# Linear layers moved to split float32r products, with h1T single-buffered and the TensorE, ScalarE and VectorE programs reordered

A Trainium2 kernel in raw Bass, reviewed for correctness before it was run.

## The reference

~~~python
import numpy as np
import jax
import jax.numpy as jnp
def _softmax(x, axis=-1):
    return jax.nn.softmax(x, axis=axis)
def _gelu(x):
    return jax.nn.gelu(x, approximate=True)
def _silu(x):
    return jax.nn.silu(x)
def _sigmoid(x):
    return jax.nn.sigmoid(x)
def _layernorm(x, axis=-1, eps=1e-05):
    m = jnp.mean(x, axis=axis, keepdims=True)
    v = jnp.var(x, axis=axis, keepdims=True)
    return (x - m) / jnp.sqrt(v + eps)
def _scatter_add(tgt, idx, src, axis=0):
    return tgt.at[idx].add(src)
def _segment_sum(src, seg, n):
    return jax.ops.segment_sum(src, seg, n)
kernel_name = 'mk_adj_preln_d1_adj_r2_8334d9'
def setup_inputs(seed: int=0):
    np.random.seed(seed)
    _w = jnp.asarray
    def _rec_inputs():
        import jax
        import jax.numpy as jnp
        _gk = jax.random.key(seed)
        x = -0.0005207 + 1.001 * jax.random.normal(jax.random.fold_in(_gk, 1), (16, 512, 128), jnp.float32)
        _a = jax.random.bernoulli(jax.random.fold_in(_gk, 2), 0.0078125, (16, 512, 512))
        _a = jnp.logical_or(_a, jnp.swapaxes(_a, -1, -2))
        _a = jnp.logical_or(_a, jnp.eye(512, dtype=bool))
        adj = _a.astype(jnp.int32)
        return (x, adj)
    x, adj = _rec_inputs()
    def _L0_gnn_setup():
        import jax, jax.numpy as jnp
        import numpy as np
        BS, N, D, R = (16, 256, 128, 2)
        key = jax.random.key(seed)
        ks = jax.random.split(key, 9)
        s = 1.0 / np.sqrt(D)
        return {'encoded_spans': jax.random.normal(ks[0], (BS, N, D), dtype=jnp.float32), 'w_rel1': jax.random.normal(ks[1], (R, D, D), dtype=jnp.float32) * s, 'w_root1': jax.random.normal(ks[2], (D, D), dtype=jnp.float32) * s, 'b1': jnp.zeros((D,), dtype=jnp.float32), 'w_rel2': jax.random.normal(ks[3], (R, D, D), dtype=jnp.float32) * s, 'w_root2': jax.random.normal(ks[4], (D, D), dtype=jnp.float32) * s, 'b2': jnp.zeros((D,), dtype=jnp.float32), 'aug_adj': jax.random.randint(ks[5], (BS, N, N), 0, 16, dtype=jnp.int64), 'punct_graph': jax.random.randint(ks[6], (BS, N, N), 0, 16, dtype=jnp.int64)}
    _L0_gnn_all = _L0_gnn_setup()
    _L0_gnn_in = {k: v for k, v in _L0_gnn_all.items() if k in ('w_rel1', 'w_root1', 'b1', 'w_rel2', 'w_root2', 'b2')}
    del _L0_gnn_all
    return {'x': x, 'adj': adj, 'L0_gnn_w_rel1': _L0_gnn_in['w_rel1'], 'L0_gnn_w_root1': _L0_gnn_in['w_root1'], 'L0_gnn_b1': _L0_gnn_in['b1'], 'L0_gnn_w_rel2': _L0_gnn_in['w_rel2'], 'L0_gnn_w_root2': _L0_gnn_in['w_root2'], 'L0_gnn_b2': _L0_gnn_in['b2']}
def reference(x, adj, L0_gnn_w_rel1, L0_gnn_w_root1, L0_gnn_b1, L0_gnn_w_rel2, L0_gnn_w_root2, L0_gnn_b2):
    import jax
    import jax.numpy as jnp
    def _L0_gnn_ref(encoded_spans, w_rel1, w_root1, b1, w_rel2, w_root2, b2, aug_adj, punct_graph):
        import jax, jax.numpy as jnp
        import numpy as np
        BS, N, D, R = (16, 256, 128, 2)
        mask_punct = (punct_graph == 1) & (aug_adj != 1)
        mask_aug = aug_adj == 1
        masks = jnp.stack([mask_punct, mask_aug]).astype(encoded_spans.dtype)
        deg = jnp.maximum(masks.sum(axis=2), 1.0)[..., None]
        def conv(x, w_rel, w_root, b):
            out = jnp.einsum('bnd,de->bne', x, w_root) + b
            for r in range(R):
                agg = jnp.einsum('bij,bid->bjd', masks[r], x) / deg[r]
                out = out + jnp.einsum('bjd,de->bje', agg, w_rel[r])
            return out
        h = jax.nn.elu(conv(encoded_spans, w_rel1, w_root1, b1))
        h = jax.nn.elu(conv(h, w_rel2, w_root2, b2))
        return h
    h = jnp.maximum(_layernorm(x, axis=-1), 0.0)
    x = x + _L0_gnn_ref(h, L0_gnn_w_rel1, L0_gnn_w_root1, L0_gnn_b1, L0_gnn_w_rel2, L0_gnn_w_root2, L0_gnn_b2, adj, adj)
    return x
_drawn_inputs = setup_inputs
def setup_inputs(seed=0):
    import zlib
    import numpy as np
    out = dict(_drawn_inputs(seed))
    spreads = {'L0_gnn_b1': (0.0, 0.1), 'L0_gnn_b2': (0.0, 0.1)}
    factors = {}
    for name, (base, spread) in spreads.items():
        noise = np.random.default_rng([zlib.crc32(name.encode()), seed]).standard_normal(out[name].shape)
        drawn = base * np.exp(spread * noise) if base else spread * noise
        out[name] = jnp.asarray(drawn.astype(out[name].dtype))
    for name, factor in factors.items():
        out[name] = (out[name] * factor).astype(out[name].dtype)
    return out
~~~

## The kernel before

This version passed the check below.

~~~python
from contextlib import ExitStack
import concourse.bass as bass
from concourse import mybir
F32 = mybir.dt.float32
F32R = mybir.dt.float32r
BF16 = mybir.dt.bfloat16
I32 = mybir.dt.int32
ALU = mybir.AluOpType
ACT = mybir.ActivationFunctionType
P = 128
EPS = 1e-5
UNROLL = 2
class Batch:
    def __init__(self, step0, pairs, offset):
        self.value = step0 + offset
        self.parity = offset % 2
        self.earlier = pairs + offset // 2
def graph_block_kernel(nc, x, adj, w_rel1, w_root1, b1, w_rel2, w_root2, b2, out):
    BATCHES, N, D = x.shape
    K = N // P
    HALF = K // 2
    FIRST, LAST = -2, BATCHES + 1
    assert D == P and N == K * P and K % 2 == 0 and BATCHES % 2 == 0
    LOOP_FIRST = 2
    PAIRS = (BATCHES - 2 - LOOP_FIRST) // UNROLL
    x_rows = x.rearrange("b (k p) d -> b p k d", p=P)
    adj_rows = adj.rearrange("b (k p) j -> b p k j", p=P)
    out_rows = out.rearrange("b (k p) d -> b p k d", p=P)
    with ExitStack() as ctx:
        def sb(name, shape, dt):
            return ctx.enter_context(nc.sbuf_tensor(name, shape, dt))
        def psum(name, shape, dt):
            return ctx.enter_context(nc.psum_tensor(name, shape, dt))
        def sem(name):
            return ctx.enter_context(nc.semaphore(name))
        x_all = sb("x_all", [P, BATCHES * K, D], F32)
        adj_in = [sb(f"adj_in{i}", [P, K, N], I32) for i in range(2)]
        mask = [sb(f"mask{i}", [P, K, N], F32R) for i in range(2)]
        w_root = [sb(f"w_root_l{i}", [P, D], F32) for i in range(2)]
        w_rel = [sb(f"w_rel_l{i}", [P, D], F32) for i in range(2)]
        w_rel_empty = [sb(f"w_rel_empty_l{i}", [P, D], F32) for i in range(2)]
        bias_in = sb("bias_in", [P, 2], F32)
        bias = sb("bias", [P, 2], F32)
        zeros = sb("zeros", [P, 1], F32)
        ones = sb("ones", [P, 1], BF16)
        ident = sb("ident", [P, P], F32)
        minus_half = sb("minus_half", [P, K], F32)
        minus_one = sb("minus_one", [P, K], F32)
        eps = sb("eps", [P, K], F32)
        block_stats = sb("block_stats", [P, K, 6], F32)
        mean_var = sb("mean_var", [P, K, 2], F32)
        var_eps = sb("var_eps", [P, K], F32)
        neg_mean = sb("neg_mean", [P, K], F32)
        rstd = sb("rstd", [P, K], F32)
        shift = sb("shift", [P, K], F32)
        h0 = sb("h0", [P, K, D], F32)
        h0_hi = sb("h0_hi", [P, K, D], F32R)
        h0_lo = sb("h0_lo", [P, K, D], F32R)
        h0T = sb("h0T", [P, N], F32)
        h1_hi = sb("h1_hi", [P, K, D], F32R)
        h1_lo = sb("h1_lo", [P, K, D], F32R)
        h1T = [sb(f"h1T{i}", [P, N], F32) for i in range(2)]
        h2T = sb("h2T", [P, N], F32)
        expT = [sb(f"expT_l{i}", [P, N], F32) for i in range(2)]
        nT = [sb(f"nT_l{i}", [P, N], F32) for i in range(2)]
        deg = sb("deg", [P, K], F32)
        rdeg = sb("rdeg", [P, K], F32)
        rdeg_row = [sb(f"rdeg_row{i}", [P, N], F32) for i in range(2)]
        out_sb = [sb(f"out_sb{i}", [P, K, D], F32) for i in range(2)]
        agg_ps = [psum(f"agg_ps_l{i}", [P, N], F32) for i in range(2)]
        v_ps = [psum(f"v_ps_l{i}", [P, N], F32) for i in range(2)]
        h0T_ps = psum("h0T_ps", [P, N], F32)
        h1_ps = psum("h1_ps", [P, K, D], F32)
        h2_ps = psum("h2_ps", [P, K, D], F32)
        deg_ps = psum("deg_ps", [P, N], F32)
        x_loaded = [sem(f"x_loaded{i}") for i in range(2)]
        adj_loaded = [sem(f"adj_loaded{i}") for i in range(2)]
        out_stored = [sem(f"out_stored{i}") for i in range(2)]
        weights_loaded = sem("weights_loaded")
        constants_set = sem("constants_set")
        rstd_prep = sem("rstd_prep")
        rstd_done = sem("rstd_done")
        h0_lo_done = sem("h0_lo_done")
        h0_done = sem("h0_done")
        h0_hi_done = sem("h0_hi_done")
        h0T_done = sem("h0T_done")
        h1_hi_done = sem("h1_hi_done")
        rdeg_row_done = sem("rdeg_row_done")
        exp_done = [sem(f"exp_done_l{i}") for i in range(2)]
        mask_done = sem("mask_done")
        block_stats_done = sem("block_stats_done")
        stats_done = sem("stats_done")
        deg_done = sem("deg_done")
        rdeg_done = sem("rdeg_done")
        n_done = [sem(f"n_done_l{i}") for i in range(2)]
        expm1_done = [sem(f"expm1_done_l{i}") for i in range(2)]
        h_done = [sem(f"h_done_l{i}") for i in range(2)]
        h1_lo_done = sem("h1_lo_done")
        bias_done = sem("bias_done")
        out_done = sem("out_done")
        empty_relation_done = sem("empty_relation_done")
        agg_done = [sem(f"agg_done_l{i}") for i in range(2)]
        mask_half_used = sem("mask_half_used")
        linear_done = [sem(f"linear_done_l{i}") for i in range(2)]
        deg_summed = sem("deg_summed")
        h0_transposed = sem("h0_transposed")
        h1_transposed = sem("h1_transposed")
        h2_transposed = sem("h2_transposed")
        rdeg_spread = sem("rdeg_spread")
        def exists(batch):
            return not isinstance(batch.value, int) or 0 <= batch.value < BATCHES
        def wait(eng, semaphore, count):
            if not isinstance(count, int) or count > 0:
                eng.wait_ge(semaphore, count)
        def run_steps(eng, step):
            def peeled(s):
                step(lambda k: Batch(s - s % 2, (s - s % 2) // 2, s % 2 + k))
            for s in range(FIRST, LOOP_FIRST):
                peeled(s)
            with eng.Fori(0, PAIRS) as pair:
                for u in range(UNROLL):
                    step(lambda k, u=u: Batch(2 * pair, pair, LOOP_FIRST + u + k))
            for s in range(LOOP_FIRST + UNROLL * PAIRS, LAST + 1):
                peeled(s)
        def x_block(b, k):
            return x_all[:, bass.ds(b.value * K + k, 1), :]
        block = ctx.enter_context(nc.Block())
        @block.sync
        def _(sp):
            def load_x(b):
                wait(sp, stats_done, b.value - 1)
                sp.dma_start(x_all[:, bass.ds(b.value * K, K), :], x_rows[bass.ds(b.value, 1), :, :, :].rearrange("b p k d -> p (b k) d")
                             ).then_inc(x_loaded[b.parity], 16)
            def load_adj(b):
                wait(sp, mask_done, b.value - 1)
                sp.dma_start(adj_in[b.parity][:], adj_rows[bass.ds(b.value, 1), :, :, :].rearrange("b p k j -> p (b k) j")
                             ).then_inc(adj_loaded[b.parity], 16)
            def store(b):
                wait(sp, out_done, b.value + 1)
                sp.dma_start(out_rows[bass.ds(b.value, 1), :, :, :].rearrange("b p k d -> p (b k) d"), out_sb[b.parity][:]
                             ).then_inc(out_stored[b.parity], 16)
            def step(at):
                if exists(at(2)):
                    load_x(at(2))
                    load_adj(at(2))
                if exists(at(-2)):
                    store(at(-2))
            run_steps(sp, step)
            for stored in out_stored:
                sp.wait_ge(stored, 16 * BATCHES // 2)
        @block.tensor
        def _(pe):
            def bias_with_empty_relation():
                pe.wait_ge(constants_set, 1)
                pe.wait_ge(weights_loaded, 16 * 8)
                for layer in range(2):
                    mm = nc.tensor.matmul(deg_ps[:, layer:layer + 1], w_rel_empty[layer][:], zeros[:],
                                          start=True, stop=True)
                mm.then_inc(empty_relation_done, 1)
            def aggregate(layer, b, h_hi, h_lo):
                wait(pe, n_done[layer], b.value)
                for k in range(K):
                    nc.tensor.matmul(agg_ps[layer][:], h_hi[:, k, :], mask[b.parity][:, k, :],
                                     start=(k == 0), stop=False)
                    mm = nc.tensor.matmul(agg_ps[layer][:], h_lo[:, k, :], mask[b.parity][:, k, :],
                                          start=False, stop=(k == K - 1))
                    if layer == 1 and k == HALF - 1:
                        mm.then_inc(mask_half_used, 1)
                mm.then_inc(agg_done[layer], 1)
            def linear(layer, b, hT):
                wait(pe, h_done[layer], b.value)
                nc.tensor.matmul(v_ps[layer][:], w_root[layer][:], hT[:], start=True, stop=False)
                pe.wait_ge(n_done[layer], b.value + 1)
                nc.tensor.matmul(v_ps[layer][:], w_rel[layer][:], nT[layer][:], start=False, stop=True
                                 ).then_inc(linear_done[layer], 1)
            def layer1(b):
                pe.wait_ge(h0_hi_done, b.value + 1)
                pe.wait_ge(h0_lo_done, b.value + 1)
                aggregate(0, b, h0_hi, h0_lo)
            def layer2(b):
                pe.wait_ge(h1_hi_done, b.value + 1)
                pe.wait_ge(h1_lo_done, b.value + 1)
                aggregate(1, b, h1_hi, h1_lo)
            def sum_degrees(b):
                pe.wait_ge(mask_done, b.value + 1)
                pe.wait_ge(bias_done, 1)
                wait(pe, rdeg_row_done, b.value)
                halves = mask[b.parity][:].bitcast(BF16).rearrange("p k (j t) -> p k j t", t=2)
                for j in range(K):
                    for k in range(K):
                        mm = nc.tensor.matmul(deg_ps[:, j:j + 1], halves[:, k, j * P:(j + 1) * P, 1], ones[:],
                                              start=(k == 0), stop=(k == K - 1))
                mm.then_inc(deg_summed, 1)
            def spread_rdeg(b):
                pe.wait_ge(rdeg_done, b.value + 1)
                for j in range(K):
                    mm = nc.tensor.transpose(deg_ps[:, j * P:(j + 1) * P],
                                             rdeg[:, j:j + 1].to_broadcast([P, P]), ident[:])
                mm.then_inc(rdeg_spread, 1)
            def transpose_h0(b):
                pe.wait_ge(h0_done, b.value + 1)
                wait(pe, h0T_done, b.value)
                for k in range(K):
                    mm = nc.tensor.transpose(h0T_ps[:, k * P:(k + 1) * P], h0[:, k, :], ident[:])
                mm.then_inc(h0_transposed, 1)
            def transpose_h1(b):
                pe.wait_ge(h_done[0], b.value + 1)
                wait(pe, h1_lo_done, b.value)
                for k in range(K):
                    mm = nc.tensor.transpose(h1_ps[:, k, :], h1T[b.parity][:, k * P:(k + 1) * P], ident[:])
                mm.then_inc(h1_transposed, 1)
            def transpose_h2(b):
                pe.wait_ge(h_done[1], b.value + 1)
                wait(pe, out_done, b.value)
                for k in range(K):
                    mm = nc.tensor.transpose(h2_ps[:, k, :], h2T[:, k * P:(k + 1) * P], ident[:])
                mm.then_inc(h2_transposed, 1)
            def step(at):
                if exists(at(0)):
                    layer1(at(0))
                if exists(at(-2)):
                    transpose_h2(at(-2))
                if exists(at(-1)):
                    layer2(at(-1))
                if exists(at(0)):
                    pe.wait_ge(h0T_done, at(0).value + 1)
                    linear(0, at(0), h0T)
                if exists(at(-1)):
                    linear(1, at(-1), h1T[at(-1).parity])
                if exists(at(1)):
                    sum_degrees(at(1))
                    transpose_h0(at(1))
                if exists(at(0)):
                    transpose_h1(at(0))
                if exists(at(1)):
                    spread_rdeg(at(1))
            bias_with_empty_relation()
            run_steps(pe, step)
        @block.scalar
        def _(act):
            for layer, (rel, root, b) in enumerate(((w_rel1, w_root1, b1), (w_rel2, w_root2, b2))):
                act.dma_start(w_rel_empty[layer][:], rel[0]).then_inc(weights_loaded, 16)
                act.dma_start(w_rel[layer][:], rel[1]).then_inc(weights_loaded, 16)
                act.dma_start(w_root[layer][:], root).then_inc(weights_loaded, 16)
                act.dma_start(bias_in[:, layer:layer + 1], b.rearrange("(p a) -> p a", a=1)
                              ).then_inc(weights_loaded, 16)
            def round_h1(b):
                act.wait_ge(h1_transposed, b.value + 1)
                wait(act, agg_done[1], b.value)
                nc.scalar.activation(h1_hi[:], h1_ps[:], ACT.Copy).then_inc(h1_hi_done, 1)
            def copy_rdeg(b):
                act.wait_ge(rdeg_spread, b.value + 1)
                wait(act, n_done[1], b.value - 1)
                nc.scalar.activation(rdeg_row[b.parity][:], deg_ps[:], ACT.Copy).then_inc(rdeg_row_done, 1)
            def normalise(b):
                act.wait_ge(rstd_done, b.value + 1)
                wait(act, h0_transposed, b.value)
                wait(act, h0_lo_done, b.value)
                for k in range(K):
                    a = nc.scalar.activation(h0[:, k:k + 1, :], x_block(b, k), ACT.Relu,
                                             bias=shift[:, k:k + 1], scale=rstd[:, k:k + 1])
                a.then_inc(h0_done, 1)
                act.wait_ge(h0_done, b.value + 1)
                wait(act, agg_done[0], b.value)
                nc.scalar.activation(h0_hi[:], h0[:], ACT.Copy).then_inc(h0_hi_done, 1)
            def copy_h0T(b):
                act.wait_ge(h0_transposed, b.value + 1)
                wait(act, linear_done[0], b.value)
                nc.scalar.activation(h0T[:], h0T_ps[:], ACT.Copy).then_inc(h0T_done, 1)
            def exp(layer, b):
                act.wait_ge(linear_done[layer], b.value + 1)
                wait(act, h_done[layer], b.value)
                nc.scalar.activation(expT[layer][:], v_ps[layer][:], ACT.Exp, bias=bias[:, layer:layer + 1]
                                     ).then_inc(exp_done[layer], 1)
            def step(at):
                if exists(at(-1)):
                    round_h1(at(-1))
                if exists(at(0)):
                    copy_rdeg(at(0))
                if exists(at(1)):
                    normalise(at(1))
                if exists(at(0)):
                    exp(0, at(0))
                if exists(at(-1)):
                    exp(1, at(-1))
                if exists(at(1)):
                    copy_h0T(at(1))
            act.wait_ge(bias_done, 1)
            run_steps(act, step)
        @block.vector
        def _(dve):
            def add_bias():
                dve.wait_ge(empty_relation_done, 1)
                dve.wait_ge(weights_loaded, 16 * 8)
                nc.vector.tensor_tensor(bias[:], deg_ps[:, 0:2], bias_in[:], ALU.add).then_inc(bias_done, 1)
            def rest_h1(b):
                dve.wait_ge(h1_hi_done, b.value + 1)
                wait(dve, agg_done[1], b.value)
                nc.vector.tensor_tensor(h1_lo[:], h1_ps[:], h1_hi[:].bitcast(F32), ALU.subtract
                                        ).then_inc(h1_lo_done, 1)
            def divide_by_degree(layer, b):
                dve.wait_ge(agg_done[layer], b.value + 1)
                dve.wait_ge(rdeg_row_done, b.value + 1)
                wait(dve, linear_done[layer], b.value)
                nc.vector.tensor_tensor(nT[layer][:], agg_ps[layer][:], rdeg_row[b.parity][:], ALU.mult
                                        ).then_inc(n_done[layer], 1)
            def make_mask(b, half):
                ks = slice(half * HALF, (half + 1) * HALF)
                if half == 0:
                    dve.wait_ge(adj_loaded[b.parity], 16 * (b.earlier + 1))
                    wait(dve, mask_half_used, b.value - 1)
                else:
                    wait(dve, agg_done[1], b.value - 1)
                ts = nc.vector.tensor_scalar(mask[b.parity][:, ks, :], adj_in[b.parity][:, ks, :],
                                             1.0, None, ALU.is_equal)
                if half == 1:
                    ts.then_inc(mask_done, 1)
            def statistics(b):
                dve.wait_ge(x_loaded[b.parity], 16 * (b.earlier + 1))
                wait(dve, stats_done, b.value)
                for k in range(K):
                    bn = nc.vector.bn_stats(block_stats[:, k, :], x_block(b, k))
                bn.then_inc(block_stats_done, 1)
            def await_statistics(b):
                dve.wait_ge(block_stats_done, b.value + 1)
                wait(dve, rstd_done, b.value)
            def mean_and_variance(b):
                for k in range(K):
                    bn = nc.vector.bn_aggr(mean_var[:, k, :], block_stats[:, k, :])
                bn.then_inc(stats_done, 1)
            def expm1(layer, b):
                dve.wait_ge(exp_done[layer], b.value + 1)
                nc.vector.tensor_scalar(expT[layer][:], expT[layer][:], -1.0, 0.0, ALU.add, ALU.min
                                        ).then_inc(expm1_done[layer], 1)
            def elu(layer, b, hT):
                dve.wait_ge(expm1_done[layer], b.value + 1)
                if layer == 0:
                    wait(dve, linear_done[1], b.value - 1)
                else:
                    wait(dve, h2_transposed, b.value)
                nc.vector.scalar_tensor_tensor(hT[:], v_ps[layer][:], bias[:, layer:layer + 1],
                                               expT[layer][:], ALU.add, ALU.max).then_inc(h_done[layer], 1)
            def reciprocal_degree(b):
                dve.wait_ge(deg_summed, b.value + 1)
                nc.vector.tensor_scalar(deg[:], deg_ps[:, 0:K], 1.0, None, ALU.max).then_inc(deg_done, 1)
                dve.wait_ge(deg_done, b.value + 1)
                wait(dve, rdeg_spread, b.value)
                nc.vector.reciprocal(rdeg[:], deg[:]).then_inc(rdeg_done, 1)
            def add_x(b):
                dve.wait_ge(h2_transposed, b.value + 1)
                wait(dve, out_stored[b.parity], 16 * b.earlier)
                nc.vector.tensor_tensor(out_sb[b.parity][:], h2_ps[:], x_all[:, bass.ds(b.value * K, K), :],
                                        ALU.add).then_inc(out_done, 1)
            def step(at):
                if exists(at(-1)):
                    rest_h1(at(-1))
                if exists(at(0)):
                    divide_by_degree(0, at(0))
                if exists(at(-2)):
                    add_x(at(-2))
                if exists(at(1)):
                    make_mask(at(1), 0)
                if exists(at(2)):
                    statistics(at(2))
                if exists(at(-1)):
                    divide_by_degree(1, at(-1))
                if exists(at(2)):
                    await_statistics(at(2))
                if exists(at(1)):
                    make_mask(at(1), 1)
                if exists(at(2)):
                    mean_and_variance(at(2))
                if exists(at(0)):
                    expm1(0, at(0))
                    elu(0, at(0), h1T[at(0).parity])
                if exists(at(1)):
                    reciprocal_degree(at(1))
                if exists(at(-1)):
                    expm1(1, at(-1))
                    elu(1, at(-1), h2T)
            add_bias()
            run_steps(dve, step)
        @block.gpsimd
        def _(pool):
            nc.gpsimd.memset(ones[:], 1.0)
            nc.gpsimd.memset(minus_half[:], -0.5)
            nc.gpsimd.memset(minus_one[:], -1.0)
            nc.gpsimd.memset(eps[:], EPS)
            nc.gpsimd.memset(zeros[:], 0.0)
            nc.gpsimd.memset(ident[:], 0.0).then_inc(rstd_prep, 1)
            pool.wait_ge(rstd_prep, 1)
            nc.gpsimd.affine_select(out=ident[:], in_=ident[:], compare_op=ALU.not_equal, fill=1.0, base=0,
                                    pattern=[[-1, P]], channel_multiplier=1).then_inc(constants_set, 1)
            def inverse_deviation(b):
                pool.wait_ge(stats_done, b.value + 1)
                wait(pool, h0_done, b.value)
                nc.gpsimd.tensor_tensor(var_eps[:], mean_var[:, :, 1], eps[:], ALU.add)
                nc.gpsimd.tensor_tensor(neg_mean[:], mean_var[:, :, 0], minus_one[:], ALU.mult
                                        ).then_inc(rstd_prep, 1)
                pool.wait_ge(rstd_prep, 2 * b.value + 2)
                nc.gpsimd.tensor_tensor(rstd[:], var_eps[:], minus_half[:], ALU.pow).then_inc(rstd_prep, 1)
                pool.wait_ge(rstd_prep, 2 * b.value + 3)
                nc.gpsimd.tensor_tensor(shift[:], neg_mean[:], rstd[:], ALU.mult).then_inc(rstd_done, 1)
            def rest_h0(b):
                pool.wait_ge(h0_hi_done, b.value + 1)
                wait(pool, agg_done[0], b.value)
                nc.gpsimd.tensor_tensor(h0_lo[:], h0[:], h0_hi[:].bitcast(F32), ALU.subtract
                                        ).then_inc(h0_lo_done, 1)
            def step(at):
                if exists(at(1)):
                    rest_h0(at(1))
                if exists(at(2)):
                    inverse_deviation(at(2))
            run_steps(pool, step)
_INS = ['x', 'adj', 'L0_gnn_w_rel1', 'L0_gnn_w_root1', 'L0_gnn_b1', 'L0_gnn_w_rel2', 'L0_gnn_w_root2', 'L0_gnn_b2']
def kernel(**inputs):
    import numpy as _np
    import concourse.bacc as _bacc
    from concourse import mybir as _mybir
    from concourse.bass_utils import run_bass_kernel_spmd as _run
    nc = _bacc.Bacc("TRN2", target_bir_lowering=False, num_devices=1)
    arrays, args = {}, []
    for name in _INS:
        a = _np.ascontiguousarray(inputs[name])
        arrays[f"in_{name}_dram"] = a
        args.append(nc.dram_tensor(f"in_{name}_dram", a.shape, _mybir.dt.from_np(a.dtype), kind="ExternalInput").ap())
    out = nc.dram_tensor("out_dram", inputs["x"].shape, _mybir.dt.float32, kind="ExternalOutput").ap()
    graph_block_kernel(nc, *args, out)
    r = _run(nc, [arrays], core_ids=[0])
    return r.results[0]["out_dram"]
~~~

## The change

The root and relation products, formerly plain float32 matmuls, become three float32r matmuls each. Weights and activations are split into a rounded part and a remainder, and only the remainder-by-remainder term is dropped. ScalarE makes the rounded parts; GpSimd and VectorE make the remainders. Each layer's product is divided into a root half and a relation half, so that TensorE has other work while the splits are made. The second layer's activation and the transpose of h1 move one step later, and h1T needs only one buffer.

~~~diff
--- before.py
+++ after.py
@@ -35,10 +35,12 @@
             return ctx.enter_context(nc.semaphore(name))
         x_all = sb("x_all", [P, BATCHES * K, D], F32)
         adj_in = [sb(f"adj_in{i}", [P, K, N], I32) for i in range(2)]
         mask = [sb(f"mask{i}", [P, K, N], F32R) for i in range(2)]
-        w_root = [sb(f"w_root_l{i}", [P, D], F32) for i in range(2)]
-        w_rel = [sb(f"w_rel_l{i}", [P, D], F32) for i in range(2)]
+        ROOT, REL = 0, 1
+        weights = sb("weights", [P, 2, 2, D], F32)
+        weights_hi = sb("weights_hi", [P, 2, 2, D], F32R)
+        weights_lo = sb("weights_lo", [P, 2, 2, D], F32R)
         w_rel_empty = [sb(f"w_rel_empty_l{i}", [P, D], F32) for i in range(2)]
         bias_in = sb("bias_in", [P, 2], F32)
         bias = sb("bias", [P, 2], F32)
         zeros = sb("zeros", [P, 1], F32)
@@ -55,15 +57,20 @@
         shift = sb("shift", [P, K], F32)
         h0 = sb("h0", [P, K, D], F32)
         h0_hi = sb("h0_hi", [P, K, D], F32R)
         h0_lo = sb("h0_lo", [P, K, D], F32R)
-        h0T = sb("h0T", [P, N], F32)
+        h0T_hi = sb("h0T_hi", [P, N], F32R)
+        h0T_lo = sb("h0T_lo", [P, N], F32R)
         h1_hi = sb("h1_hi", [P, K, D], F32R)
         h1_lo = sb("h1_lo", [P, K, D], F32R)
-        h1T = [sb(f"h1T{i}", [P, N], F32) for i in range(2)]
+        h1T = sb("h1T", [P, N], F32)
+        h1T_hi = sb("h1T_hi", [P, N], F32R)
+        h1T_lo = sb("h1T_lo", [P, N], F32R)
         h2T = sb("h2T", [P, N], F32)
         expT = [sb(f"expT_l{i}", [P, N], F32) for i in range(2)]
         nT = [sb(f"nT_l{i}", [P, N], F32) for i in range(2)]
+        nT_hi = [sb(f"nT_hi_l{i}", [P, N], F32R) for i in range(2)]
+        nT_lo = [sb(f"nT_lo_l{i}", [P, N], F32R) for i in range(2)]
         deg = sb("deg", [P, K], F32)
         rdeg = sb("rdeg", [P, K], F32)
         rdeg_row = [sb(f"rdeg_row{i}", [P, N], F32) for i in range(2)]
         out_sb = [sb(f"out_sb{i}", [P, K, D], F32) for i in range(2)]
@@ -80,11 +87,17 @@
         constants_set = sem("constants_set")
         rstd_prep = sem("rstd_prep")
         rstd_done = sem("rstd_done")
         h0_lo_done = sem("h0_lo_done")
+        h1T_lo_done = sem("h1T_lo_done")
+        n_lo_done = [sem(f"n_lo_done_l{i}") for i in range(2)]
+        weights_lo_done = sem("weights_lo_done")
         h0_done = sem("h0_done")
         h0_hi_done = sem("h0_hi_done")
-        h0T_done = sem("h0T_done")
+        h0T_hi_done = sem("h0T_hi_done")
+        h1T_hi_done = sem("h1T_hi_done")
+        n_hi_done = [sem(f"n_hi_done_l{i}") for i in range(2)]
+        weights_hi_done = sem("weights_hi_done")
         h1_hi_done = sem("h1_hi_done")
         rdeg_row_done = sem("rdeg_row_done")
         exp_done = [sem(f"exp_done_l{i}") for i in range(2)]
         mask_done = sem("mask_done")
@@ -95,8 +108,9 @@
         n_done = [sem(f"n_done_l{i}") for i in range(2)]
         expm1_done = [sem(f"expm1_done_l{i}") for i in range(2)]
         h_done = [sem(f"h_done_l{i}") for i in range(2)]
         h1_lo_done = sem("h1_lo_done")
+        h0T_lo_done = sem("h0T_lo_done")
         bias_done = sem("bias_done")
         out_done = sem("out_done")
         empty_relation_done = sem("empty_relation_done")
         agg_done = [sem(f"agg_done_l{i}") for i in range(2)]
@@ -156,32 +170,34 @@
                 for layer in range(2):
                     mm = nc.tensor.matmul(deg_ps[:, layer:layer + 1], w_rel_empty[layer][:], zeros[:],
                                           start=True, stop=True)
                 mm.then_inc(empty_relation_done, 1)
-            def aggregate(layer, b, h_hi, h_lo):
+            def aggregate(layer, b, h_hi, h_hi_done, h_lo, h_lo_done):
                 wait(pe, n_done[layer], b.value)
+                pe.wait_ge(h_hi_done, b.value + 1)
                 for k in range(K):
                     nc.tensor.matmul(agg_ps[layer][:], h_hi[:, k, :], mask[b.parity][:, k, :],
                                      start=(k == 0), stop=False)
+                pe.wait_ge(h_lo_done, b.value + 1)
+                for k in range(K):
                     mm = nc.tensor.matmul(agg_ps[layer][:], h_lo[:, k, :], mask[b.parity][:, k, :],
                                           start=False, stop=(k == K - 1))
                     if layer == 1 and k == HALF - 1:
                         mm.then_inc(mask_half_used, 1)
                 mm.then_inc(agg_done[layer], 1)
-            def linear(layer, b, hT):
+            def product(layer, which, hT_hi, hT_lo, hT_lo_done, b):
+                v = v_ps[layer][:]
+                nc.tensor.matmul(v, weights_hi[:, layer, which, :], hT_hi[:], start=(which == ROOT), stop=False)
+                nc.tensor.matmul(v, weights_lo[:, layer, which, :], hT_hi[:], start=False, stop=False)
+                pe.wait_ge(hT_lo_done, b.value + 1)
+                return nc.tensor.matmul(v, weights_hi[:, layer, which, :], hT_lo[:], start=False, stop=(which == REL))
+            def root(layer, b, hT_hi, hT_hi_done, hT_lo, hT_lo_done):
                 wait(pe, h_done[layer], b.value)
-                nc.tensor.matmul(v_ps[layer][:], w_root[layer][:], hT[:], start=True, stop=False)
-                pe.wait_ge(n_done[layer], b.value + 1)
-                nc.tensor.matmul(v_ps[layer][:], w_rel[layer][:], nT[layer][:], start=False, stop=True
-                                 ).then_inc(linear_done[layer], 1)
-            def layer1(b):
-                pe.wait_ge(h0_hi_done, b.value + 1)
-                pe.wait_ge(h0_lo_done, b.value + 1)
-                aggregate(0, b, h0_hi, h0_lo)
-            def layer2(b):
-                pe.wait_ge(h1_hi_done, b.value + 1)
-                pe.wait_ge(h1_lo_done, b.value + 1)
-                aggregate(1, b, h1_hi, h1_lo)
+                pe.wait_ge(hT_hi_done, b.value + 1)
+                product(layer, ROOT, hT_hi, hT_lo, hT_lo_done, b)
+            def rel(layer, b):
+                pe.wait_ge(n_hi_done[layer], b.value + 1)
+                product(layer, REL, nT_hi[layer], nT_lo[layer], n_lo_done[layer], b).then_inc(linear_done[layer], 1)
             def sum_degrees(b):
                 pe.wait_ge(mask_done, b.value + 1)
                 pe.wait_ge(bias_done, 1)
                 wait(pe, rdeg_row_done, b.value)
@@ -198,17 +214,17 @@
                                              rdeg[:, j:j + 1].to_broadcast([P, P]), ident[:])
                 mm.then_inc(rdeg_spread, 1)
             def transpose_h0(b):
                 pe.wait_ge(h0_done, b.value + 1)
-                wait(pe, h0T_done, b.value)
+                wait(pe, h0T_lo_done, b.value)
                 for k in range(K):
                     mm = nc.tensor.transpose(h0T_ps[:, k * P:(k + 1) * P], h0[:, k, :], ident[:])
                 mm.then_inc(h0_transposed, 1)
             def transpose_h1(b):
                 pe.wait_ge(h_done[0], b.value + 1)
                 wait(pe, h1_lo_done, b.value)
                 for k in range(K):
-                    mm = nc.tensor.transpose(h1_ps[:, k, :], h1T[b.parity][:, k * P:(k + 1) * P], ident[:])
+                    mm = nc.tensor.transpose(h1_ps[:, k, :], h1T[:, k * P:(k + 1) * P], ident[:])
                 mm.then_inc(h1_transposed, 1)
             def transpose_h2(b):
                 pe.wait_ge(h_done[1], b.value + 1)
                 wait(pe, out_done, b.value)
@@ -216,33 +232,37 @@
                     mm = nc.tensor.transpose(h2_ps[:, k, :], h2T[:, k * P:(k + 1) * P], ident[:])
                 mm.then_inc(h2_transposed, 1)
             def step(at):
                 if exists(at(0)):
-                    layer1(at(0))
+                    aggregate(0, at(0), h0_hi, h0_hi_done, h0_lo, h0_lo_done)
+                if exists(at(-1)):
+                    transpose_h1(at(-1))
+                if exists(at(0)):
+                    root(0, at(0), h0T_hi, h0T_hi_done, h0T_lo, h0T_lo_done)
                 if exists(at(-2)):
                     transpose_h2(at(-2))
                 if exists(at(-1)):
-                    layer2(at(-1))
-                if exists(at(0)):
-                    pe.wait_ge(h0T_done, at(0).value + 1)
-                    linear(0, at(0), h0T)
-                if exists(at(-1)):
-                    linear(1, at(-1), h1T[at(-1).parity])
-                if exists(at(1)):
+                    aggregate(1, at(-1), h1_hi, h1_hi_done, h1_lo, h1_lo_done)
+                if exists(at(0)):
+                    rel(0, at(0))
+                if exists(at(-1)):
+                    root(1, at(-1), h1T_hi, h1T_hi_done, h1T_lo, h1T_lo_done)
+                if exists(at(1)):
+                    transpose_h0(at(1))
                     sum_degrees(at(1))
-                    transpose_h0(at(1))
-                if exists(at(0)):
-                    transpose_h1(at(0))
+                if exists(at(-1)):
+                    rel(1, at(-1))
                 if exists(at(1)):
                     spread_rdeg(at(1))
+            pe.wait_ge(weights_lo_done, 1)
             bias_with_empty_relation()
             run_steps(pe, step)
         @block.scalar
         def _(act):
             for layer, (rel, root, b) in enumerate(((w_rel1, w_root1, b1), (w_rel2, w_root2, b2))):
                 act.dma_start(w_rel_empty[layer][:], rel[0]).then_inc(weights_loaded, 16)
-                act.dma_start(w_rel[layer][:], rel[1]).then_inc(weights_loaded, 16)
-                act.dma_start(w_root[layer][:], root).then_inc(weights_loaded, 16)
+                act.dma_start(weights[:, layer, REL, :], rel[1]).then_inc(weights_loaded, 16)
+                act.dma_start(weights[:, layer, ROOT, :], root).then_inc(weights_loaded, 16)
                 act.dma_start(bias_in[:, layer:layer + 1], b.rearrange("(p a) -> p a", a=1)
                               ).then_inc(weights_loaded, 16)
             def round_h1(b):
                 act.wait_ge(h1_transposed, b.value + 1)
@@ -262,30 +282,45 @@
                 a.then_inc(h0_done, 1)
                 act.wait_ge(h0_done, b.value + 1)
                 wait(act, agg_done[0], b.value)
                 nc.scalar.activation(h0_hi[:], h0[:], ACT.Copy).then_inc(h0_hi_done, 1)
-            def copy_h0T(b):
+            def round_h0T(b):
                 act.wait_ge(h0_transposed, b.value + 1)
                 wait(act, linear_done[0], b.value)
-                nc.scalar.activation(h0T[:], h0T_ps[:], ACT.Copy).then_inc(h0T_done, 1)
+                nc.scalar.activation(h0T_hi[:], h0T_ps[:], ACT.Copy).then_inc(h0T_hi_done, 1)
+            def round_h1T(b):
+                act.wait_ge(h_done[0], b.value + 1)
+                wait(act, linear_done[1], b.value)
+                nc.scalar.activation(h1T_hi[:], h1T[:], ACT.Copy).then_inc(h1T_hi_done, 1)
+            def round_n(layer, b):
+                act.wait_ge(n_done[layer], b.value + 1)
+                wait(act, linear_done[layer], b.value)
+                nc.scalar.activation(nT_hi[layer][:], nT[layer][:], ACT.Copy).then_inc(n_hi_done[layer], 1)
             def exp(layer, b):
                 act.wait_ge(linear_done[layer], b.value + 1)
                 wait(act, h_done[layer], b.value)
                 nc.scalar.activation(expT[layer][:], v_ps[layer][:], ACT.Exp, bias=bias[:, layer:layer + 1]
                                      ).then_inc(exp_done[layer], 1)
             def step(at):
-                if exists(at(-1)):
+                if exists(at(-2)):
+                    exp(1, at(-2))
+                if exists(at(0)):
+                    copy_rdeg(at(0))
+                if exists(at(-1)):
+                    round_h1T(at(-1))
                     round_h1(at(-1))
                 if exists(at(0)):
-                    copy_rdeg(at(0))
+                    round_n(0, at(0))
                 if exists(at(1)):
                     normalise(at(1))
                 if exists(at(0)):
                     exp(0, at(0))
                 if exists(at(-1)):
-                    exp(1, at(-1))
-                if exists(at(1)):
-                    copy_h0T(at(1))
+                    round_n(1, at(-1))
+                if exists(at(1)):
+                    round_h0T(at(1))
+            act.wait_ge(weights_loaded, 16 * 8)
+            nc.scalar.activation(weights_hi[:], weights[:], ACT.Copy).then_inc(weights_hi_done, 1)
             act.wait_ge(bias_done, 1)
             run_steps(act, step)
         @block.vector
         def _(dve):
@@ -300,11 +335,16 @@
                                         ).then_inc(h1_lo_done, 1)
             def divide_by_degree(layer, b):
                 dve.wait_ge(agg_done[layer], b.value + 1)
                 dve.wait_ge(rdeg_row_done, b.value + 1)
-                wait(dve, linear_done[layer], b.value)
+                wait(dve, n_lo_done[layer], b.value)
                 nc.vector.tensor_tensor(nT[layer][:], agg_ps[layer][:], rdeg_row[b.parity][:], ALU.mult
                                         ).then_inc(n_done[layer], 1)
+            def rest_h0T(b):
+                dve.wait_ge(h0T_hi_done, b.value + 1)
+                wait(dve, linear_done[0], b.value)
+                nc.vector.tensor_tensor(h0T_lo[:], h0T_ps[:], h0T_hi[:].bitcast(F32), ALU.subtract
+                                        ).then_inc(h0T_lo_done, 1)
             def make_mask(b, half):
                 ks = slice(half * HALF, (half + 1) * HALF)
                 if half == 0:
                     dve.wait_ge(adj_loaded[b.parity], 16 * (b.earlier + 1))
@@ -334,9 +374,10 @@
                                         ).then_inc(expm1_done[layer], 1)
             def elu(layer, b, hT):
                 dve.wait_ge(expm1_done[layer], b.value + 1)
                 if layer == 0:
-                    wait(dve, linear_done[1], b.value - 1)
+                    wait(dve, h1_transposed, b.value)
+                    wait(dve, h1T_lo_done, b.value)
                 else:
                     wait(dve, h2_transposed, b.value)
                 nc.vector.scalar_tensor_tensor(hT[:], v_ps[layer][:], bias[:, layer:layer + 1],
                                                expT[layer][:], ALU.add, ALU.max).then_inc(h_done[layer], 1)
@@ -351,18 +392,21 @@
                 wait(dve, out_stored[b.parity], 16 * b.earlier)
                 nc.vector.tensor_tensor(out_sb[b.parity][:], h2_ps[:], x_all[:, bass.ds(b.value * K, K), :],
                                         ALU.add).then_inc(out_done, 1)
             def step(at):
+                if exists(at(-2)):
+                    expm1(1, at(-2))
+                    elu(1, at(-2), h2T)
+                if exists(at(0)):
+                    divide_by_degree(0, at(0))
                 if exists(at(-1)):
                     rest_h1(at(-1))
-                if exists(at(0)):
-                    divide_by_degree(0, at(0))
                 if exists(at(-2)):
                     add_x(at(-2))
-                if exists(at(1)):
-                    make_mask(at(1), 0)
                 if exists(at(2)):
                     statistics(at(2))
+                if exists(at(1)):
+                    make_mask(at(1), 0)
                 if exists(at(-1)):
                     divide_by_degree(1, at(-1))
                 if exists(at(2)):
                     await_statistics(at(2))
@@ -371,14 +415,12 @@
                 if exists(at(2)):
                     mean_and_variance(at(2))
                 if exists(at(0)):
                     expm1(0, at(0))
-                    elu(0, at(0), h1T[at(0).parity])
+                    elu(0, at(0), h1T)
                 if exists(at(1)):
                     reciprocal_degree(at(1))
-                if exists(at(-1)):
-                    expm1(1, at(-1))
-                    elu(1, at(-1), h2T)
+                    rest_h0T(at(1))
             add_bias()
             run_steps(dve, step)
         @block.gpsimd
         def _(pool):
@@ -405,13 +447,32 @@
                 pool.wait_ge(h0_hi_done, b.value + 1)
                 wait(pool, agg_done[0], b.value)
                 nc.gpsimd.tensor_tensor(h0_lo[:], h0[:], h0_hi[:].bitcast(F32), ALU.subtract
                                         ).then_inc(h0_lo_done, 1)
+            def rest_h1T(b):
+                pool.wait_ge(h1T_hi_done, b.value + 1)
+                wait(pool, linear_done[1], b.value)
+                nc.gpsimd.tensor_tensor(h1T_lo[:], h1T[:], h1T_hi[:].bitcast(F32), ALU.subtract
+                                        ).then_inc(h1T_lo_done, 1)
+            def rest_n(layer, b):
+                pool.wait_ge(n_hi_done[layer], b.value + 1)
+                wait(pool, linear_done[layer], b.value)
+                nc.gpsimd.tensor_tensor(nT_lo[layer][:], nT[layer][:], nT_hi[layer][:].bitcast(F32), ALU.subtract
+                                        ).then_inc(n_lo_done[layer], 1)
             def step(at):
+                if exists(at(-1)):
+                    rest_h1T(at(-1))
+                if exists(at(0)):
+                    rest_n(0, at(0))
                 if exists(at(1)):
                     rest_h0(at(1))
+                if exists(at(-1)):
+                    rest_n(1, at(-1))
                 if exists(at(2)):
                     inverse_deviation(at(2))
+            pool.wait_ge(weights_hi_done, 1)
+            nc.gpsimd.tensor_tensor(weights_lo[:], weights[:], weights_hi[:].bitcast(F32), ALU.subtract
+                                    ).then_inc(weights_lo_done, 1)
             run_steps(pool, step)
 _INS = ['x', 'adj', 'L0_gnn_w_rel1', 'L0_gnn_w_root1', 'L0_gnn_b1', 'L0_gnn_w_rel2', 'L0_gnn_w_root2', 'L0_gnn_b2']
 def kernel(**inputs):
     import numpy as _np
~~~

## The check

The check is the build for the chip, then a run in the instruction-level simulator with its race detector on. The run must end, and the outputs must be finite and agree with the reference within bounds. The ways it can end:

A. it passes
B. a data race: two accesses to the same memory (SBUF, PSUM or DRAM) that nothing orders, a PSUM bank conflict among them
C. a semaphore race: a wait that different increments can meet, or an increment or clear that is not ordered with a wait and can change what the wait sees
D. deadlock or hang: instructions wait on each other for ever, whether the build finds the cycle, the simulator stops, or the run times out
E. NaN or inf turns up in an output or on the way
F. wrong values: finite, but they differ from the reference by more than the check allows
G. a read of memory that was never written or still holds another tile's data, or an access out of bounds
H. the build refuses the kernel: no space, an operand or instruction that the hardware rules do not allow, or a check of the builder such as low-precision accumulation
I. the chip stops the program with an error

## The review, before the run

Step s handles batch s + k for `at(k)`. Steps run from -2 to 17, with 2 to 13 in the loop.

**h1T, now one buffer.** VectorE writes it in `elu(0, b)`. Its readers for b-1 are TensorE's transpose, ScalarE's `round_h1T` and GpSimd's `rest_h1T`.
- `wait(dve, h1_transposed, b.value)` covers the first.
- `wait(dve, h1T_lo_done, b.value)` covers the third. It also covers the second, because `rest_h1T` waits on `h1T_hi_done`.
- `root(1)` reads only h1T_hi and h1T_lo, so no reader is left out.

**h1T_hi, h1T_lo.** Both writers wait for `linear_done[1]` >= b. That increment comes from `rel(1, b-1)`, after `root(1, b-1)` has waited on `h1T_lo_done`. GpSimd's read of h1T_hi is therefore finished too.

**h0T_ps, h0T_hi, h0T_lo.** ScalarE reads the bank first, and VectorE follows after `h0T_hi_done`, so the two reads never meet in one bank. The next `transpose_h0` waits for `h0T_lo_done` >= b. Both SBUF writers wait for `linear_done[0]` >= b.

**nT and its parts.** VectorE rewrites nT only after `n_lo_done[layer]` >= b, which implies ScalarE's read. TensorE no longer reads nT. nT_hi and nT_lo wait for `linear_done[layer]` >= b.

**Masks.** `aggregate` now runs four hi matmuls and then four lo matmuls. `mask_half_used` fires at lo k = 1. Blocks 0 and 1 are finished then, and lo k = 2, 3 read only the other half, which is guarded by `agg_done[1]`. `sum_degrees` still makes TensorE wait on `mask_done` one step before `aggregate(0)`.

**PSUM.** Eight tensors of 2 KiB fill the eight banks. `v_ps[layer]` stays open from root to rel, but other groups and transposes use other banks. Root's first matmul has start set, rel's first does not, and rel's last has stop. Root waits on `h_done[layer]` >= b, after both exp and elu of b-1 have read the bank. h1_ps is read by ScalarE and then VectorE, and rewritten after `h1_lo_done`.

**Deadlock, step s.**
- TensorE's `transpose_h2(s-2)` needs `elu(1, s-2)`, first in VectorE's step. That needs `exp(1, s-2)`, first in ScalarE's step, and then `rel(1, s-2)` from step s-1.
- `aggregate(1, s-1)` needs `round_h1` and `rest_h1`. These need `transpose_h1(s-1)`, earlier on TensorE, and `elu(0, s-1)` from the last step.
- `rel(0, s)` needs `divide_by_degree(0, s)`, `round_n` and `rest_n`. GpSimd's preceding `rest_h1T` depends on ScalarE's earlier `round_h1T`.
- `rel(1, s-1)` needs ScalarE to pass `exp(0, s)`, released by `rel(0, s)`, and GpSimd to pass `rest_h0(s+1)`, released by `normalise`.
- VectorE's last item, `rest_h0T(s+1)`, needs `round_h0T(s+1)`. That follows `transpose_h0(s+1)`, and TensorE has already passed it.
- Every edge points backwards, so there is no cycle.

**Start and end.** The chain is weights DMA (8 x 16 = 128), weights_hi, weights_lo, empty relation, then bias. ScalarE issues weights_hi before it waits on `bias_done`. At s = 17, exp, elu, transpose, add and store of batch 15 all run. In the first loop trip the `at(-2)` waits have count 0 and pass.

**Semaphores.** x, adj and out loads keep one transfer in flight per parity semaphore. The new semaphores each have a single producer engine.

**Build.** SBUF use is about 120 KiB per partition. The removed names (`w_root`, `w_rel`, `h0T`, `h0T_done`) have no remaining uses. Matmul operands are F32R on both sides. Only one input of `rest_h0T` is in PSUM. GpSimd touches no PSUM. The `[P, 2, 2, D]` patterns have three free dimensions and are contiguous.

**Numerics.** hi·hi + lo·hi + hi·lo drops a second-order term, and the earlier aggregation already relied on the same rounding split. ROOT and REL indices match the DMAs, and `rel[1]` is the non-empty relation.

**Least trusted.** The h1T reuse and the precision of the three-term product deserve the least trust. The waits close the first, and the size of the dropped term makes the second unlikely to matter.

A 0.88, B 0.03, C 0.01, D 0.02, E 0.005, F 0.025, G 0.005, H 0.02, I 0.005

Forecast: A

## The result

The version passed the check.

## Why

The version passed. What follows is read from the code; every broken variant named here was not run.

**h1T, cut from two buffers to one.** VectorE writes it in `elu(0, b)`. Its readers for batch b-1 are TensorE's transpose, ScalarE's `round_h1T` and GpSimd's `rest_h1T`. The new lines are `wait(dve, h1_transposed, b.value)` and `wait(dve, h1T_lo_done, b.value)`. The second also covers ScalarE, because `rest_h1T` first waits on `h1T_hi_done`. Keeping the old `wait(dve, linear_done[1], b.value - 1)` would have been one batch short: it only shows batch b-2 finished. Batch b-1's readers would then have been ordered before the write only indirectly, because `exp(0, b)` waits on `rel(0, b)`, whose `round_n(0, b)` and `rest_n(0, b)` stand after those readers in their engines' programs.

**The half-mask signal.** `aggregate` now runs all hi matmuls before the lo matmuls. `if layer == 1 and k == HALF - 1:` sits in the lo loop, so `mask_half_used` fires after blocks 0 and 1 have been read by both passes. Left in the hi loop, it would have let `make_mask(b, 0)` overwrite blocks that the lo pass still had to read.

**v_ps, open from `root` to `rel`.** `start=(which == ROOT)` opens the group once, and `stop=(which == REL)` on the last matmul closes it. The eight PSUM tensors are 2 KiB per partition each, so each fills one bank and no other group clears this one. A start on rel's first matmul would have dropped the root product. `wait(pe, h_done[layer], b.value)` keeps `root` behind the exp and elu that read the bank for the batch before.

**Remainders.** nT is rewritten after `wait(dve, n_lo_done[layer], b.value)`, by which time both halves of the split have been made from it. `nT_hi` and `nT_lo` wait on `linear_done[layer]`. h0T_ps is read by ScalarE and then, after `h0T_hi_done`, by VectorE. The next transpose waits on `h0T_lo_done`.

**Start-up.** ScalarE issues the `weights_hi` copy before `act.wait_ge(bias_done, 1)`. The bias needs `empty_relation_done` from TensorE, which first waits on `weights_lo_done` from GpSimd, which waits on `weights_hi_done`. With ScalarE's two lines exchanged, these four engines would have waited in a ring.

**Steady state.** In step s, TensorE's `transpose_h2(s-2)` needs `elu(1, s-2)`, now first on VectorE. That needs `exp(1, s-2)`, now first on ScalarE, which needs `rel(1, s-2)` from step s-1. `rel(1, s-1)` needs `round_n(1, s-1)`, which stands after `exp(0, s)` on ScalarE. `rel(0, s)`, which releases that exp, stands earlier on TensorE.

**Numbers.** Each product keeps hi·hi, lo·hi and hi·lo, and only lo·lo is dropped. Nothing shown gives the size of the float32r rounding or the check's bounds. The pass settles that the total error was inside them, not by how much. It also does not show whether the change is faster.

## On a chip

The float32r rounding on silicon, and so the margin of the three-term product, is shown by nothing here, and a simulator pass gives no time for a chip. The SBUF page of the Trainium skill says that VectorE and GpSimd share a port pair under an exclusive lock, so the added GpSimd subtractions may block some VectorE instructions, or be blocked by them; this is a matter of speed and was not run.

## The review in hindsight

The forecast was right. Two steps decided it. For h1T the review listed every reader and matched each to a wait, noting that `h1T_lo_done` also covers ScalarE's read and that `root(1)` no longer reads h1T. For deadlock it followed step s across the engines and checked that each awaited item stands earlier, including the start-up chain, where it noted that ScalarE "issues weights_hi before it waits on `bias_done`".

One sentence is loose: "In the first loop trip the `at(-2)` waits have count 0 and pass." At step 2 `at(-2)` is batch 0, so only the reuse waits, such as `wait(act, h_done[layer], b.value)`, have count 0. The data waits, such as `act.wait_ge(linear_done[layer], b.value + 1)`, have count 1. That one is met by `rel(1, 0)`, which TensorE issues in step 1. The conclusion stands, but this hand-over from the unrolled steps into the loop deserved to be worked out.

The numerics line rests on the aggregation having used the same split. There the mask is exact in one piece, so that is weaker support for a product of two split operands than the wording suggests.

## What to carry to other kernels

When a double buffer becomes single, list every reader of the buffer again and recompute each reuse count, because a wait written for two buffers is one batch too short. When one loop is split in two, check that each "half used" signal moved to the last pass that reads the half. When engine programs are reordered and new start-up waits added, write out who releases each wait and confirm that the releasing line stands earlier, the lines before the loop included.
